# A change to a kernel

A Trainium2 kernel in Tile. Each change is traced through the code before it is run; then its result is given, and at the end why.

## The inputs

From the reference program:

~~~python
kernel_name = 'mk_macaron_d2_jaxref_r8_69f16f'
~~~

The reference program's inputs, by name, type and shape:

~~~text
L0_attn_x: float32 [16, 256, 128]
L0_attn_w_qkv: float32 [384, 128]
L0_attn_w_proj: float32 [128, 128]
L0_ffn_W_r: float32 [128, 128]
L0_ffn_W_k: float32 [128, 128]
L0_ffn_W_v: float32 [128, 128]
L0_ffn_mu_r: float32 [128]
L0_ffn_mu_k: float32 [128]
L1_attn_Wq: float32 [128, 128]
L1_attn_bq: float32 [128]
L1_attn_Wk: float32 [128, 128]
L1_attn_Wv: float32 [128, 128]
L1_attn_bv: float32 [128]
L1_attn_Wo: float32 [128, 128]
L1_attn_bo: float32 [128]
L1_attn_lna_w: float32 [128]
L1_attn_lnb_w: float32 [128]
L1_attn_lnc_w: float32 [8]
L1_attn_lnd_w: float32 [8]
L1_attn_lq_w: float32 [8, 8]
L1_attn_lq_b: float32 [8]
L1_attn_lk_w: float32 [8, 8]
L1_attn_lk_b: float32 [8]
L1_attn_lv_w: float32 [8, 8]
L1_attn_lv_b: float32 [8]
L1_attn_threshold: float32 []
L1_attn_temp_base: float32 []
L1_attn_factor: float32 []
L1_ffn_Wr: float32 [128, 8]
L1_ffn_br: float32 [8]
L1_ffn_W1: float32 [8, 128, 256]
L1_ffn_b1: float32 [8, 256]
L1_ffn_W2: float32 [8, 256, 128]
L1_ffn_b2: float32 [8, 128]
~~~

## The kernel

This version passes the check below. Parts that the changes do not touch are left out, as marked.

~~~python
from contextlib import ExitStack
import numpy as np
import concourse.bass as bass
import concourse.tile as tile
from concourse import mybir
from concourse._compat import with_exitstack
from concourse.masks import make_causal_mask, make_identity
F32 = mybir.dt.float32
BF16 = mybir.dt.bfloat16
AF = mybir.ActivationFunctionType
ALU = mybir.AluOpType
AX = mybir.AxisListType
PSUM = bass.MemoryType.PSUM
P = 128
B, T, C = 16, 256, 128
NT = B * T // P
TPB = T // P
NBLK = NT // 4
H, HD = 16, 8
NG, GH = 4, 4
VW = HD + 1
NE, FF = 8, 256
NFC = FF // P
LN_EPS = 1e-5
NEG = -1e30
MATS = ["rT", "kT", "vT", "a0vT", "projT", "qT1", "kT1", "vT1", "oT1", "lqT", "lkT", "lvT"]
ROWS = ["bq", "bo", "lnc", "lnd", "lqb", "lkb", "lvb"]
COLS = ["mu_r", "mu_k", "lna", "lnb", "bv"]
@with_exitstack
def macaron_kernel(
# ... lines 31 to 39 left out
    wr_in: bass.AP,
    w1_in: bass.AP,
    b1_in: bass.AP,
    w2_in: bass.AP,
    b2_in: bass.AP,
    out: bass.AP,
):
    nc = tc.nc
    V, S, G, PE = nc.vector, nc.scalar, nc.gpsimd, nc.tensor
    keep = ctx.enter_context(tc.tile_pool(name="keep", bufs=1))
    ps = ctx.enter_context(tc.tile_pool(name="ps", bufs=2, space=PSUM))
    def kept(name, shape, dt=F32):
        return keep.tile(shape, dt, tag=name, name=name)
    def bank(tag, name):
        return ps.tile([P, 512], F32, tag=tag, name=name)
    x = kept("x", [P, NT, C])
    x_src = x_in.rearrange("b (t p) c -> p (b t) c", p=P)
    out_dst = out.rearrange("b (t p) c -> p (b t) c", p=P)
    mats = kept("mats", [P, len(MATS), P])
    cols = kept("cols", [P, len(COLS)])
    nc.scalar.dma_start(cols, cols_in)
    for n in range(NBLK):
        nc.sync.dma_start(x[:, 4 * n : 4 * n + 4, :], x_src[:, 4 * n : 4 * n + 4, :])
    nc.scalar.dma_start(mats[:, 0:3, :], mats_in[:, 0:3, :])
    nc.scalar.dma_start(mats[:, 3:, :], mats_in[:, 3:, :])
    qkpad = kept("qkpad", [P, 2, NG, P])
    nc.scalar.dma_start(qkpad, qkpad_in)
    rows = kept("rows", [P, len(ROWS), P])
    nc.gpsimd.dma_start(rows.rearrange("p r c -> p (r c)"), rows_in.partition_broadcast(P))
    br = kept("br", [P, NE])
    nc.gpsimd.dma_start(br, br_in.partition_broadcast(P))
    scal = kept("scal", [P, 3])
    nc.gpsimd.dma_start(scal, scal_in.partition_broadcast(P))
    wr = kept("wr", [P, NE])
    nc.gpsimd.dma_start(wr, wr_in)
    b1 = kept("b1", [P, NE, NFC])
    nc.gpsimd.dma_start(b1, b1_in)
    b2 = kept("b2", [NE, C])
    nc.gpsimd.dma_start(b2, b2_in)
    w1 = kept("w1", [P, NE, FF])
    nc.sync.dma_start(w1, w1_in.rearrange("e h f -> h e f"))
    w2 = kept("w2", [P, NE, NFC, C])
    for e in range(NE):
        nc.sync.dma_start(w2[:, e], w2_in[e].rearrange("(c p) h -> p c h", p=P))
    mat = {n: mats[:, i, :] for i, n in enumerate(MATS)}
    row = {n: rows[:, i, :] for i, n in enumerate(ROWS)}
    col = {n: cols[:, i : i + 1] for i, n in enumerate(COLS)}
    ident = kept("ident", [P, P])
    make_identity(nc, ident)
    ident_b = kept("ident_b", [P, P], BF16)
    make_identity(nc, ident_b)
    causal_b = kept("causal_b", [P, P], BF16)
    make_causal_mask(nc, causal_b, mask_val=NEG)
    ones = kept("ones", [P, P])
    G.memset(ones, 1.0)
    eps = kept("eps", [P, 1])
    G.memset(eps, LN_EPS)
    m100 = kept("m100", [P, 1])
    G.memset(m100, -100.0)
    pos = kept("pos", [P, TPB])
    G.iota(pos, pattern=[[P, TPB]], base=0, channel_multiplier=1, allow_small_or_imprecise_dtypes=True)
    first = kept("first", [P, NE])
    G.iota(first, pattern=[[-1, NE]], base=NE, channel_multiplier=0, allow_small_or_imprecise_dtypes=True)
    vpad = [kept(f"vpad{i}", [P, TPB, H, 32]) for i in range(2)]
    for a in vpad:
        G.memset(a, 0.0)
        G.memset(a[:, :, :, HD:VW], 1.0)
    big = [kept(f"big{i}", [P, NT, C]) for i in range(5)]
    def norm_stats(pool):
        mv = pool.tile([P, NT, 2], F32, tag="mv", name="mv", bufs=1)
        for t in range(NT):
            st = pool.tile([P, 6], F32, tag="st", name="st", bufs=4)
            V.bn_stats(st, x[:, t, :])
            V.bn_aggr(mv[:, t, :], st)
        rstd = pool.tile([P, NT], F32, tag="rstd", name="rstd", bufs=1)
        S.activation(rstd, mv[:, :, 1], AF.Sqrt, bias=eps[:, 0:1])
        V.reciprocal(rstd, rstd)
        return mv, rstd
    def norm_transposed(pool, stats, t0, n):
        mv, rstd = stats
        xh = pool.tile([P, n, C], F32, tag="xh", name="xh")
        pt = bank("m", "xh_t")
        for i in range(n):
            t = t0 + i
            V.tensor_scalar(
                xh[:, i, :], x[:, t, :], mv[:, t, 0:1], rstd[:, t : t + 1], ALU.subtract, ALU.mult
            )
            PE.transpose(pt[:, i * P : (i + 1) * P], xh[:, i, :], ident)
        return pt
    def ffn0(name):
        with tc.tile_pool(name=name, bufs=2) as wk:
            stats = norm_stats(wk)
            for n in range(NBLK):
                pt = norm_transposed(wk, stats, 4 * n, 4)
                xT = wk.tile([P, 2, T + 1], F32, tag="xT", name="xT")
                G.memset(xT[:, :, 0:1], 0.0)
                S.copy(xT[:, :, 1:], pt.rearrange("p (b t) -> p b t", b=2))
                d = wk.tile([P, 2, T], F32, tag="d", name="d")
                G.tensor_tensor(d, xT[:, :, 1:], xT[:, :, 0:T], ALU.subtract)
                xr = wk.tile([P, 2, T], F32, tag="xr", name="xr")
                xk = wk.tile([P, 2, T], F32, tag="xk", name="xk")
                V.scalar_tensor_tensor(xk, d, col["mu_k"], xT[:, :, 0:T], ALU.mult, ALU.add)
                V.scalar_tensor_tensor(xr, d, col["mu_r"], xT[:, :, 0:T], ALU.mult, ALU.add)
                xr = xr.rearrange("p b t -> p (b t)")
                xk = xk.rearrange("p b t -> p (b t)")
                pk = bank("s", "pk")
                PE.matmul(pk, mat["kT"], xk, start=True, stop=True)
                kr = wk.tile([P, 512], F32, tag="kr", name="kr")
                S.activation(kr, pk, AF.Relu)
                ka = wk.tile([P, 512], F32, tag="ka", name="ka")
                G.tensor_tensor(ka, kr, kr, ALU.mult)
                pr = bank("u", "pr")
                for i in range(4):
                    c = slice(i * P, (i + 1) * P)
                    PE.matmul(pr[:, c], xr[:, c], mat["rT"], start=True, stop=True)
                sg = wk.tile([P, 512], F32, tag="sg", name="sg")
                S.activation(sg, pr, AF.Sigmoid)
                pv = bank("pt", "pv")
                for i in range(4):
                    c = slice(i * P, (i + 1) * P)
                    PE.matmul(pv[:, c], ka[:, c], mat["vT"], start=True, stop=True)
                rv = wk.tile([P, 512], F32, tag="rv", name="rv")
                V.tensor_tensor(rv, pv, sg, ALU.mult)
                xb = x[:, 4 * n : 4 * n + 4, :].rearrange("p t c -> p (t c)")
                V.scalar_tensor_tensor(xb, rv, 0.5, xb, ALU.mult, ALU.add)
    def pipelined(items, stages, lags):
        for i in range(len(items) + lags[-1]):
            for stage, lag in zip(stages, lags):
                if 0 <= i - lag < len(items):
                    stage(items[i - lag])
    def head_out(u, h):
        g, r = (h // GH) % 2, 32 * (h % GH)
        return u[r : r + 32, g * T : (g + 1) * T]
    def turned_back(us):
        pm = bank("m", "u_t")
        for g in range(2):
            for t in range(TPB):
                o = (t * 2 + g) * P
                PE.transpose(pm[:, o : o + P], us[:, g * T + t * P : g * T + (t + 1) * P], ident)
        return pm.rearrange("p (t h w) -> p t h w", t=TPB, w=32)
    def attn0():
        with tc.tile_pool(name="attn0", bufs=2) as wk:
            stats = norm_stats(wk)
            seq, head = {}, {}
            def prepare(b):
                pt = norm_transposed(wk, stats, TPB * b, TPB)
                xT = wk.tile([P, T], F32, tag="xT", name="xT")
                S.copy(xT, pt[:, :T])
                qT = wk.tile([P, NG, T], F32, tag="qT", name="qT")
                kT = wk.tile([P, NG, T], F32, tag="kT", name="kT")
                for w, dst in ((0, qT), (1, kT)):
                    for g in range(0, NG, 2):
                        pq = bank("m", "pq")
                        for i in range(2):
                            PE.matmul(
                                pq[:, i * T : (i + 1) * T], qkpad[:, w, g + i, :], xT, start=True, stop=True
                            )
                        d = dst[:, g : g + 2, :].rearrange("p g t -> p (g t)")
                        if w == 0:
                            S.mul(d, pq, HD**-0.5)
                        else:
                            V.tensor_copy(d, pq)
                pv = bank("m", "pv0")
                for t in range(TPB):
                    c = slice(t * P, (t + 1) * P)
                    PE.matmul(pv[:, c], xT[:, c], mat["a0vT"], start=True, stop=True)
                va = vpad[b % 2]
                V.tensor_copy(
                    va[:, :, :, 0:HD], pv[:, :T].rearrange("p (t h d) -> p t h d", t=TPB, h=H)
                )
                W = H * VW
                v0, v1 = va[:, 0, :, 0:VW], va[:, 1, :, 0:VW]
                psum = bank("m", "psum_v")
                PE.matmul(psum[:, 0:W], ones, v1, start=True, stop=True)
                PE.matmul(psum[:, W : 2 * W], ones, v0, start=True, stop=False)
                PE.matmul(psum[:, W : 2 * W], ones, v1, start=False, stop=True)
                vs = wk.tile([P, 2, H, VW], F32, tag="vs", name="vs")
                S.copy(vs.rearrange("p k h d -> p (k h d)"), psum[:, : 2 * W])
                negm = wk.tile([P, H, TPB], F32, tag="negm", name="negm")
                seq[b] = {"qT": qT, "kT": kT, "va": va, "vs": vs, "negm": negm}
            def scores(item):
                b, h = item
                if b == 0 and h == 0:
                    prepare(0)
                if h == 8 and b + 1 < B:
                    prepare(b + 1)
                if h == 7 and b > 0:
                    finish(b - 1)
                qT, kT, negm = seq[b]["qT"], seq[b]["kT"], seq[b]["negm"]
                g, r = h // GH, 32 * (h % GH)
                rr = slice(r, r + HD)
                s = bank("s", "s0")
                PE.matmul(s[:, 0:P], qT[rr, g, 0:P], kT[rr, g, 0:P], start=True, stop=False)
                PE.matmul(s[:, 0:P], ident_b, causal_b, start=False, stop=True)
                PE.matmul(s[:, P : 3 * P], qT[rr, g, P:T], kT[rr, g, :], start=True, stop=False)
                PE.matmul(s[:, 2 * P : 3 * P], ident_b, causal_b, start=False, stop=True)
                e = wk.tile([P, 3 * P], F32, tag="e", name="e", bufs=3)
                V.tensor_scalar(e, s[:, : 3 * P], -100.0, 100.0, ALU.max, ALU.min)
                V.tensor_reduce(negm[:, h, 0:1], e[:, 0:P], AX.X, ALU.max, negate=True)
                V.tensor_reduce(negm[:, h, 1:2], e[:, P : 3 * P], AX.X, ALU.max, negate=True)
                S.activation(e[:, 0:P], e[:, 0:P], AF.Exp, bias=negm[:, h, 0:1])
                S.activation(e[:, P : 3 * P], e[:, P : 3 * P], AF.Exp, bias=negm[:, h, 1:2])
                head[item] = e
            def turn(item):
                e = head[item]
                pt = bank("pt", "pt0")
                for i in range(3):
                    c = slice(i * P, (i + 1) * P)
                    PE.transpose(pt[:, c], e[:, c], ident)
                eT = wk.tile([P, 3 * P], F32, tag="eT", name="eT", bufs=3)
                S.copy(eT, pt[:, : 3 * P])
                head[item] = eT
            def weigh(item):
                b, h = item
                eT = head.pop(item)
                va = seq[b]["va"]
                if h % 8 == 0:
                    seq[b]["u"] = bank("u", "u0")
                u = head_out(seq[b]["u"], h)
                PE.matmul(u, va[:, 0, h, :], eT[:, 0:T], start=True, stop=False)
                PE.matmul(u[:, P:T], va[:, 1, h, :], eT[:, T:], start=False, stop=True)
                if h % 8 == 7:
                    us = wk.tile([P, 512], F32, tag="us", name="us")
                    V.tensor_copy(us, seq[b]["u"])
                    seq[b]["us"] = us
            def gather(item):
                b, h = item
                if h % 8 < 7:
                    return
                q = seq[b]
                u = turned_back(q["us"])
                hs = slice(h - 7, h + 1)
                if h == 7:
                    q["uf"] = wk.tile([P, TPB, H, VW], F32, tag="uf", name="uf")
                    q["em"] = wk.tile([P, H], F32, tag="em", name="em")
                uf = q["uf"]
                S.activation(q["em"][:, hs], q["negm"][:, hs, 0], AF.Exp, bias=m100[:, 0:1])
                V.tensor_tensor(
                    uf[:, 0, hs], q["vs"][:, 0, hs], q["em"][:, hs].unsqueeze(2).to_broadcast([P, 8, VW]), ALU.mult
                )
                V.tensor_tensor(uf[:, 0, hs], u[:, 0, :, 0:VW], uf[:, 0, hs], ALU.add)
                V.tensor_copy(uf[:, 1, hs], u[:, 1, :, 0:VW])
                if h == H - 1:
                    combine(b)
            def combine(b):
                vs, uf = seq[b]["vs"], seq[b]["uf"]
                full = [P, H, VW]
                r = wk.tile([P, TPB, H], F32, tag="r", name="r")
                V.tensor_scalar(r, uf[:, :, :, HD], 1e-6, None, ALU.add)
                V.reciprocal(r, r)
                for t in range(TPB):
                    G.tensor_tensor(uf[:, t], uf[:, t], r[:, t].unsqueeze(2).to_broadcast(full), ALU.mult)
                    V.scalar_tensor_tensor(
                        uf[:, t].rearrange("p h d -> p (h d)"),
                        vs[:, 1].rearrange("p h d -> p (h d)"),
                        1e-8,
                        uf[:, t].rearrange("p h d -> p (h d)"),
                        ALU.mult,
                        ALU.add,
                    )
                V.reciprocal(r, uf[:, :, :, HD])
                o = wk.tile([P, TPB, H, HD], F32, tag="o", name="o")
                V.tensor_tensor(
                    o, uf[:, :, :, 0:HD], r.unsqueeze(3).to_broadcast([P, TPB, H, HD]), ALU.mult
                )
                seq[b] = o
            def finish(b):
                o = seq.pop(b).rearrange("p t h d -> p t (h d)")
                po = bank("m", "po")
                for t in range(TPB):
                    PE.transpose(po[:, t * P : (t + 1) * P], o[:, t, :], ident)
                oT = wk.tile([P, T], F32, tag="oT", name="oT")
                S.copy(oT, po[:, :T])
                pp = bank("m", "pp")
                for t in range(TPB):
                    c = slice(t * P, (t + 1) * P)
                    PE.matmul(pp[:, c], oT[:, c], mat["projT"], start=True, stop=True)
                xb = x[:, TPB * b : TPB * (b + 1), :].rearrange("p t c -> p (t c)")
                V.tensor_tensor(xb, pp[:, :T], xb, ALU.add)
            items = [(b, h) for b in range(B) for h in range(H)]
            pipelined(items, (scores, turn, weigh, gather), (0, 2, 3, 5))
            finish(B - 1)
    def moe(name, last):
        with tc.tile_pool(name=name, bufs=2) as wk:
            stats = norm_stats(wk)
            xT = big[0].rearrange("p t c -> p (t c)")
            lg = wk.tile([P, NT, NE], F32, tag="lg", name="lg", bufs=1)
            for n in range(NBLK):
                pt = norm_transposed(wk, stats, 4 * n, 4)
                S.copy(xT[:, n * 512 : (n + 1) * 512], pt)
                pl = bank("u", "pl")
                for i in range(4):
# ... lines 332 to 342 left out
            def wide(a):
                return a.unsqueeze(2).to_broadcast(full)
            def temp(tag, shape):
                return wk.tile(shape, F32, tag=tag, name=tag, bufs=1)
            def top(tag, v):
                mx = temp(tag + "m", [P, NT])
                V.tensor_reduce(mx, v, AX.X, ALU.max)
                sel = temp(tag + "s", full)
                V.tensor_tensor(sel, v, wide(mx), ALU.is_equal)
                V.tensor_tensor(sel, sel, first.unsqueeze(1).to_broadcast(full), ALU.mult)
                at = temp(tag + "a", [P, NT])
                V.tensor_reduce(at, sel, AX.X, ALU.max)
                V.tensor_tensor(sel, sel, wide(at), ALU.is_equal)
                return mx, sel
# ... lines 357 to 372 left out
            for n in range(NBLK):
# ... lines 374 to 378 left out
                gT = wk.tile([NE, 512], F32, tag="gT", name="gT")
                S.copy(gT, pg[0:NE, :])
                pb = bank("m", "pb")
                for i in range(4):
                    c = slice(i * P, (i + 1) * P)
                    PE.matmul(pb[:, c], gT[:, c], b2, start=True, stop=True)
                xb = x[:, 4 * n : 4 * n + 4, :].rearrange("p t c -> p (t c)")
                V.tensor_tensor(xb, pb, xb, ALU.add)
                hidden = {}
                def up(e):
                    hT = wk.tile([P, NFC, 512], F32, tag="hT", name="hT", bufs=3)
                    for f, tag in ((0, "s"), (1, "u")):
                        ph = bank(tag, "ph")
                        PE.matmul(
                            ph, w1[:, e, f * P : (f + 1) * P], xT[:, n * 512 : (n + 1) * 512], start=True, stop=True
                        )
                        if f == 0:
                            S.activation(hT[:, f, :], ph, AF.Relu, bias=b1[:, e, f : f + 1])
                        else:
                            V.tensor_scalar(hT[:, f, :], ph, b1[:, e, f : f + 1], 0.0, ALU.add, ALU.max)
                    hidden[e] = hT
                def down(e):
# ... lines 401 to 416 left out
    def attn1():
# ... lines 418 to 422 left out
        with tc.tile_pool(name="attn1", bufs=2) as wk, tc.tile_pool(name="attn1k", bufs=1) as kp:
            def small(name, shape):
                return kp.tile(shape, F32, tag=name, name=name)
            def two(r):
                return r.unsqueeze(1).to_broadcast([P, TPB, P])
            def tiles(a, b):
                return a[:, TPB * b : TPB * (b + 1), :]
            def grouped(a):
                return a.rearrange("p t (h d) -> p (t h) d", d=HD)
# ... lines 432 to 438 left out
            def center_heads(pp, bias_row, dst, b, sums):
                raw = wk.tile([P, TPB, C], F32, tag="raw", name="raw")
                V.tensor_tensor(raw, pp[:, :T].rearrange("p (t c) -> p t c", t=TPB), two(bias_row), ALU.add)
                mean = wk.tile([P, TPB * H], F32, tag="mean", name="mean")
# ... lines 443 to 448 left out
                sq = wk.tile([P, TPB, C], F32, tag="sq", name="sq")
# ... lines 450 to 453 left out
            def to_rstd(a):
                S.activation(a, a, AF.Sqrt, bias=eps[:, 0:1], scale=1.0 / HD)
                V.reciprocal(a, a)
            def project_q(b):
# ... lines 458 to 460 left out
                qcT = wk.tile([P, T], F32, tag="qcT", name="qcT")
# ... lines 462 to 482 left out
            with tc.tile_pool(name="attn1p", bufs=2) as prep:
                stats = norm_stats(prep)
                for b in range(B):
                    pt = norm_transposed(prep, stats, TPB * b, TPB)
                    xa = prep.tile([P, T], F32, tag="xa", name="xa")
                    xbt = prep.tile([P, T], F32, tag="xbt", name="xbt")
                    S.activation(xa, pt[:, :T], AF.Copy, scale=col["lna"])
                    V.tensor_scalar(xbt, pt[:, :T], col["lnb"], None, ALU.mult)
                    pq = bank("s", "pq1")
                    for t in range(TPB):
                        c = slice(t * P, (t + 1) * P)
                        PE.matmul(pq[:, c], xa[:, c], mat["qT1"], start=True, stop=True)
                    for t in range(TPB):
                        V.scalar_tensor_tensor(
                            qcur[:, TPB * b + t, :], pq[:, t * P : (t + 1) * P], sc, bqs, ALU.mult, ALU.add
                        )
                    pk = bank("u", "pk1")
                    PE.matmul(pk[:, 0:T], mat["kT1"], xbt, start=True, stop=True)
                    PE.matmul(pk[:, T : 2 * T], mat["vT1"], xbt, start=True, stop=True)
                    kT = prep.tile([P, T], F32, tag="kT1", name="kT1")
                    S.mul(kT, pk[:, 0:T], sc)
                    vT = prep.tile([P, T], F32, tag="vT1", name="vT1")
                    S.activation(vT, pk[:, T : 2 * T], AF.Identity, bias=col["bv"])
                    pp = bank("pt", "pp1")
                    for t in range(TPB):
                        c = slice(t * P, (t + 1) * P)
                        PE.matmul(pp[:, c], kT[:, c], mat["lkT"], start=True, stop=True)
                    pv = bank("s", "pv1")
# ... lines 511 to 528 left out
            dsum = small("dsum", [P, 2, B])
            state = {"in_win": None, "mask": None, "done": None, "not_done": None}
            def iteration(it):
                with tc.tile_pool(name=f"attn1_{it}", bufs=2) as ip:
                    rounds(it, ip)
            def rounds(it, ip):
                to_rstd(ssq)
                seq, head = {}, {}
                in_win, mask = state["in_win"], state["mask"]
                def prepare(b):
                    va = vpad[b % 2]
                    tq = ip.tile([P, TPB, C], F32, tag="tq", name="tq")
                    V.tensor_tensor(
                        grouped(tq),
                        grouped(tiles(cq, b)),
                        ssq[:, TPB * H * b : TPB * H * (b + 1)].unsqueeze(2).to_broadcast(grp),
                        ALU.mult,
                    )
                    G.tensor_tensor(
                        qpad[:, :, :, 0:HD],
                        tq.rearrange("p t (h d) -> p t h d", h=H),
                        two(wq[:, it, :]).rearrange("p t (h d) -> p t h d", h=H),
                        ALU.mult,
                    )
                    G.tensor_copy(
                        kpad[:, :, :, 0:HD], tiles(sk, b).rearrange("p t (h d) -> p t h d", h=H)
                    )
                    G.tensor_copy(
                        va[:, :, :, 0:HD], tiles(vp, b).rearrange("p t (h d) -> p t h d", h=H)
                    )
                    if mask is not None:
                        G.tensor_copy(
                            kpad[:, :, :, HD : HD + 1].rearrange("p t h o -> p t (h o)"),
                            mask.unsqueeze(2).to_broadcast([P, TPB, H]),
                        )
                    qT = ip.tile([P, NG, T], F32, tag="qT", name="qT")
                    kT = ip.tile([P, NG, T], F32, tag="kT", name="kT")
                    for src, dst, copy in ((qpad, qT, S.copy), (kpad, kT, V.tensor_copy)):
                        src = src.rearrange("p t h w -> p t (h w)")
                        for g in range(0, NG, 2):
                            pm = bank("m", "pad_t")
                            for i in range(2):
                                for t in range(TPB):
                                    o = i * T + t * P
                                    PE.transpose(
                                        pm[:, o : o + P], src[:, t, (g + i) * P : (g + i + 1) * P], ident
                                    )
                            copy(dst[:, g : g + 2, :].rearrange("p g t -> p (g t)"), pm)
                    seq[b] = {"qT": qT, "kT": kT, "va": va}
                def scores(item):
                    b, h = item
                    if b == 0 and h == 0:
                        prepare(0)
                    if h == 9 and b + 1 < B:
                        prepare(b + 1)
                    if h == 7 and b > 0:
                        finish(b - 1)
                    qT, kT = seq[b]["qT"], seq[b]["kT"]
                    g, r = h // GH, 32 * (h % GH)
                    rr = slice(r, r + HD + 1)
                    s = bank("s", "s1")
                    for t in range(TPB):
                        PE.matmul(
                            s[:, t * T : (t + 1) * T], qT[rr, g, t * P : (t + 1) * P], kT[rr, g, :], start=True, stop=True
                        )
                    negm = ip.tile([P, TPB], F32, tag="negm", name="negm", bufs=4)
                    V.tensor_reduce(
                        negm, s.rearrange("p (t k) -> p t k", t=TPB), AX.X, ALU.max, negate=True
                    )
                    e = ip.tile([P, TPB, T], F32, tag="e", name="e", bufs=3)
                    for t in range(TPB):
                        S.activation(
                            e[:, t, :], s[:, t * T : (t + 1) * T], AF.Exp, bias=negm[:, t : t + 1]
                        )
                    head[item] = e
                def turn(item):
                    e = head[item]
                    pt = bank("pt", "pt1")
                    eT = ip.tile([P, TPB, TPB, P], F32, tag="eT", name="eT")
                    for k in range(TPB):
                        for t in range(TPB):
                            o = (k * TPB + t) * P
                            PE.transpose(pt[:, o : o + P], e[:, t, k * P : (k + 1) * P], ident)
                    dst = eT.rearrange("p k t q -> p (k t q)")
                    if item[1] % 2:
                        V.tensor_copy(dst, pt)
                    else:
                        S.copy(dst, pt)
                    head[item] = eT
                def weigh(item):
                    b, h = item
                    eT = head.pop(item)
                    if h % 8 == 0:
                        seq[b]["u"] = bank("u", "u1")
                    u = head_out(seq[b]["u"], h)
                    for k in range(TPB):
                        PE.matmul(
                            u, seq[b]["va"][:, k, h, :], eT[:, k].rearrange("p t q -> p (t q)"), start=(k == 0), stop=(k == TPB - 1)
                        )
                    if h % 8 == 7:
                        us = ip.tile([P, 512], F32, tag="us", name="us")
                        V.tensor_copy(us, seq[b]["u"])
                        seq[b]["us"] = us
                def gather(item):
                    b, h = item
                    if h % 8 < 7:
                        return
                    u = turned_back(seq[b]["us"])
                    if h == 7:
                        if it == 0:
                            o = tiles(out0, b)
                        elif it == 1:
                            o = tiles(out1, b)
                        else:
                            o = ip.tile([P, TPB, C], F32, tag="o2", name="o2")
                        seq[b]["o"] = o
                    o = seq[b]["o"]
                    rec = ip.tile([P, TPB, 8], F32, tag="rec", name="rec")
                    V.reciprocal(rec, u[:, :, :, HD])
                    if in_win is not None:
                        V.tensor_tensor(rec, rec, in_win.unsqueeze(2).to_broadcast([P, TPB, 8]), ALU.mult)
                    V.tensor_tensor(
                        o.rearrange("p t (h d) -> p t h d", h=H)[:, :, h - 7 : h + 1],
                        u[:, :, :, 0:HD],
                        rec.unsqueeze(3).to_broadcast([P, TPB, 8, HD]),
                        ALU.mult,
                    )
                    if h == H - 1:
                        update(b, o)
                def update(b, o):
                    seq[b] = o
                    if it < 2:
                        d = o
                        if it == 1:
                            d = wk.tile([P, TPB, C], F32, tag="sq", name="diff")
                            G.tensor_tensor(d, o, tiles(out0, b), ALU.subtract)
                        V.tensor_reduce(
                            dsum[:, it, b : b + 1],
                            d.rearrange("p t c -> p (t c)"),
                            AX.X,
                            ALU.add,
                            apply_absolute_value=True,
                        )
                        G.tensor_tensor(tiles(qcur, b), tiles(qcur, b), o, ALU.add)
                    else:
                        V.tensor_scalar(o, o, state["not_done"], None, ALU.mult)
                        V.scalar_tensor_tensor(o, tiles(out1, b), state["done"], o, ALU.mult, ALU.add)
                def finish(b):
                    o = seq.pop(b)
                    if it < 2:
                        project_q(b)
                        return
                    po = bank("m", "po1")
                    for t in range(TPB):
                        PE.transpose(po[:, t * P : (t + 1) * P], o[:, t, :], ident)
                    oT = wk.tile([P, T], F32, tag="qcT", name="oT")
                    S.copy(oT, po[:, :T])
                    pp = bank("m", "pp2")
                    for t in range(TPB):
                        c = slice(t * P, (t + 1) * P)
                        PE.matmul(pp[:, c], oT[:, c], mat["oT1"], start=True, stop=True)
                    y = wk.tile([P, TPB, C], F32, tag="raw", name="y")
                    V.tensor_tensor(y, pp[:, :T].rearrange("p (t c) -> p t c", t=TPB), two(row["bo"]), ALU.add)
                    G.tensor_tensor(tiles(x, b), tiles(x, b), y, ALU.add)
                items = [(b, h) for b in range(B) for h in range(H)]
                pipelined(items, (scores, turn, weigh, gather), (0, 2, 3, 5))
                finish(B - 1)
            def mean_diff(it):
                tot = small(f"tot{it}", [P, 1])
                V.tensor_reduce(tot, dsum[:, it, :], AX.X, ALU.add)
                pd = bank("m", "pd")
                PE.matmul(pd[:, 0:1], ones, tot, start=True, stop=True)
                diff = small(f"diff{it}", [P, 1])
                V.tensor_scalar(diff, pd[:, 0:1], 1.0 / (B * T * C), None, ALU.mult)
                return diff
            def steps(w):
                def clip(v):
                    return max(lo, min(T, v))
                up = clip(int(np.float32(w) * np.float32(1.1)))
                down = clip(int(np.float32(w) * np.float32(0.9))) if w > lo else clip(w)
                return up, down, clip(w)
            def flags(it, diff):
                big_d, small_d = small(f"big_d{it}", [P, 1]), small(f"small_d{it}", [P, 1])
                V.tensor_scalar(big_d, diff, 0.05, None, ALU.is_gt)
                V.tensor_scalar(small_d, diff, 0.001, None, ALU.is_lt)
                return big_d, small_d
            def set_window(it, cw):
                in_win, mask = small(f"in_win{it}", [P, TPB]), small(f"mask{it}", [P, TPB])
                V.tensor_scalar(in_win, pos, cw, None, ALU.is_lt)
                V.tensor_scalar(mask, in_win, -1.0, -NEG, ALU.add, ALU.mult)
                state["in_win"], state["mask"] = in_win, mask
# ... lines 720 to 736 left out
            for w in sorted({up, down, same}):
                u2, d2, s2 = steps(w)
                V.tensor_scalar(is_w, cw1, float(w), None, ALU.is_equal)
                V.tensor_scalar(part, large1, float(u2 - s2), float(s2), ALU.mult, ALU.add)
                V.scalar_tensor_tensor(part, small1, float(d2 - s2), part, ALU.mult, ALU.add)
                V.scalar_tensor_tensor(cw2, part, is_w, cw2, ALU.mult, ALU.add)
            set_window(2, cw2)
            iteration(2)
    ffn0("ffn0a")
    attn0()
    ffn0("ffn0b")
    moe("moe_a", last=False)
    attn1()
    moe("moe_b", last=True)
def _laid_out(i):
    f32 = np.float32
    g = {k: np.asarray(v) for k, v in i.items()}
    def per_head(w):
        m = np.zeros((C, C), f32)
        for h in range(H):
            m[h * HD : (h + 1) * HD, h * HD : (h + 1) * HD] = w.T
        return m
# ... lines 759 to 765 left out
    qkpad = np.zeros((C, 2, NG, GH, 32), f32)
    for w in range(2):
        qkpad[:, w, :, :, :HD] = wqkv[w].T.reshape(C, NG, GH, HD)
    rows = {
        "bq": g["L1_attn_bq"], "bo": g["L1_attn_bo"],
        "lnc": np.tile(g["L1_attn_lnc_w"], H), "lnd": np.tile(g["L1_attn_lnd_w"], H),
        "lqb": np.tile(g["L1_attn_lq_b"], H), "lkb": np.tile(g["L1_attn_lk_b"], H), "lvb": np.tile(g["L1_attn_lv_b"], H),
# ... lines 773 to 791 left out
def kernel(**inputs):
# ... lines 793 to 796 left out
    for name, a in _laid_out(inputs).items():
        a = np.ascontiguousarray(a)
        arrays[f"in_{name}"] = a
        args.append(nc.dram_tensor(f"in_{name}", a.shape, mybir.dt.from_np(a.dtype), kind="ExternalInput").ap())
    args.append(nc.dram_tensor("out", (B, T, C), F32, kind="ExternalOutput").ap())
# ... lines 802 to 806 left out
~~~

## The check

Each version is built for the chip and then run in the instruction-level simulator with its race detector on. The run must end, and the outputs must be finite and agree with the reference within bounds. A version can fail by a data race, a semaphore race, a deadlock, NaN or inf, wrong values, a read of memory that it has not written, or a refusal by the build. The simulator fills memory that was never written with NaN and refuses most reads of bytes that still belong to an earlier tile. Tile gives a tile its slot at its first write; tiles of one tag take their slots in the order in which the code first writes them, while other ready work may be reordered; a deadlock over slots is found when the kernel is built.

## Change 1, to the kernel above

~~~diff
--- before.py
+++ after.py
@@ -47,11 +47,12 @@
     nc = tc.nc
     V, S, G, PE = nc.vector, nc.scalar, nc.gpsimd, nc.tensor
     keep = ctx.enter_context(tc.tile_pool(name="keep", bufs=1))
-    ps = ctx.enter_context(tc.tile_pool(name="ps", bufs=2, space=PSUM))
+    ps = ctx.enter_context(tc.tile_pool(name="ps", bufs=1, space=PSUM))
+    banks = {"s": 4, "pt": 2, "u": 1, "m": 1}
     def kept(name, shape, dt=F32):
         return keep.tile(shape, dt, tag=name, name=name)
     def bank(tag, name):
-        return ps.tile([P, 512], F32, tag=tag, name=name)
+        return ps.tile([P, 512], F32, tag=tag, name=name, bufs=banks[tag])
     x = kept("x", [P, NT, C])
     x_src = x_in.rearrange("b (t p) c -> p (b t) c", p=P)
     out_dst = out.rearrange("b (t p) c -> p (b t) c", p=P)
@@ -62,8 +63,6 @@
         nc.sync.dma_start(x[:, 4 * n : 4 * n + 4, :], x_src[:, 4 * n : 4 * n + 4, :])
     nc.scalar.dma_start(mats[:, 0:3, :], mats_in[:, 0:3, :])
     nc.scalar.dma_start(mats[:, 3:, :], mats_in[:, 3:, :])
-    qkpad = kept("qkpad", [P, 2, NG, P])
-    nc.scalar.dma_start(qkpad, qkpad_in)
     rows = kept("rows", [P, len(ROWS), P])
     nc.gpsimd.dma_start(rows.rearrange("p r c -> p (r c)"), rows_in.partition_broadcast(P))
     br = kept("br", [P, NE])
@@ -76,11 +75,6 @@
     nc.gpsimd.dma_start(b1, b1_in)
     b2 = kept("b2", [NE, C])
     nc.gpsimd.dma_start(b2, b2_in)
-    w1 = kept("w1", [P, NE, FF])
-    nc.sync.dma_start(w1, w1_in.rearrange("e h f -> h e f"))
-    w2 = kept("w2", [P, NE, NFC, C])
-    for e in range(NE):
-        nc.sync.dma_start(w2[:, e], w2_in[e].rearrange("(c p) h -> p c h", p=P))
     mat = {n: mats[:, i, :] for i, n in enumerate(MATS)}
     row = {n: rows[:, i, :] for i, n in enumerate(ROWS)}
     col = {n: cols[:, i : i + 1] for i, n in enumerate(COLS)}
@@ -105,6 +99,15 @@
         G.memset(a, 0.0)
         G.memset(a[:, :, :, HD:VW], 1.0)
     big = [kept(f"big{i}", [P, NT, C]) for i in range(5)]
+    qkpad = big[4][:, 0 : 2 * NG, :].rearrange("p (w g) c -> p w g c", w=2)
+    nc.scalar.dma_start(qkpad, qkpad_in)
+    w1 = big[1][:, 0 : NE * NFC, :].rearrange("p (e c) f -> p e (c f)", e=NE)
+    w2 = big[1][:, NE * NFC :, :].rearrange("p (e c) h -> p e c h", e=NE)
+    def load_experts():
+        for e in range(NE):
+            nc.sync.dma_start(w1[:, e], w1_in[e])
+            nc.sync.dma_start(w2[:, e], w2_in[e].rearrange("(c p) h -> p c h", p=P))
+    load_experts()
     def norm_stats(pool):
         mv = pool.tile([P, NT, 2], F32, tag="mv", name="mv", bufs=1)
         for t in range(NT):
@@ -148,7 +151,7 @@
                 S.activation(kr, pk, AF.Relu)
                 ka = wk.tile([P, 512], F32, tag="ka", name="ka")
                 G.tensor_tensor(ka, kr, kr, ALU.mult)
-                pr = bank("u", "pr")
+                pr = bank("s", "pr")
                 for i in range(4):
                     c = slice(i * P, (i + 1) * P)
                     PE.matmul(pr[:, c], xr[:, c], mat["rT"], start=True, stop=True)
@@ -167,6 +170,22 @@
             for stage, lag in zip(stages, lags):
                 if 0 <= i - lag < len(items):
                     stage(items[i - lag])
+    def attend(scores, soften, turn, weigh, gather):
+        items = [(b, g) for b in range(B) for g in range(NG)]
+        def at(i):
+            return items[i] if 0 <= i < len(items) else None
+        for i in range(len(items) + 3):
+            if at(i):
+                scores(at(i))
+            if at(i - 2):
+                weigh(at(i - 2))
+            for j in range(GH):
+                if at(i):
+                    soften(at(i), j)
+                if at(i - 1):
+                    turn(at(i - 1), j)
+            if at(i - 3):
+                gather(at(i - 3))
     def head_out(u, h):
         g, r = (h // GH) % 2, 32 * (h % GH)
         return u[r : r + 32, g * T : (g + 1) * T]
@@ -180,7 +199,7 @@
     def attn0():
         with tc.tile_pool(name="attn0", bufs=2) as wk:
             stats = norm_stats(wk)
-            seq, head = {}, {}
+            seq, rows_of, cols_of = {}, {}, {}
             def prepare(b):
                 pt = norm_transposed(wk, stats, TPB * b, TPB)
                 xT = wk.tile([P, T], F32, tag="xT", name="xT")
@@ -218,58 +237,67 @@
                 negm = wk.tile([P, H, TPB], F32, tag="negm", name="negm")
                 seq[b] = {"qT": qT, "kT": kT, "va": va, "vs": vs, "negm": negm}
             def scores(item):
-                b, h = item
-                if b == 0 and h == 0:
+                b, g = item
+                if b == 0 and g == 0:
                     prepare(0)
-                if h == 8 and b + 1 < B:
+                if g == 2 and b + 1 < B:
                     prepare(b + 1)
-                if h == 7 and b > 0:
-                    finish(b - 1)
-                qT, kT, negm = seq[b]["qT"], seq[b]["kT"], seq[b]["negm"]
-                g, r = h // GH, 32 * (h % GH)
-                rr = slice(r, r + HD)
-                s = bank("s", "s0")
-                PE.matmul(s[:, 0:P], qT[rr, g, 0:P], kT[rr, g, 0:P], start=True, stop=False)
-                PE.matmul(s[:, 0:P], ident_b, causal_b, start=False, stop=True)
-                PE.matmul(s[:, P : 3 * P], qT[rr, g, P:T], kT[rr, g, :], start=True, stop=False)
-                PE.matmul(s[:, 2 * P : 3 * P], ident_b, causal_b, start=False, stop=True)
-                e = wk.tile([P, 3 * P], F32, tag="e", name="e", bufs=3)
+                qT, kT = seq[b]["qT"], seq[b]["kT"]
+                ss = [bank("s", "s0") for _ in range(GH)]
+                for o, n, q in ((0, P, 0), (P, T, P)):
+                    for j, s in enumerate(ss):
+                        r = slice(32 * j, 32 * j + HD)
+                        PE.matmul(s[:, o : o + n], qT[r, g, q : q + P], kT[r, g, 0:n], start=True, stop=False)
+                    for s in ss:
+                        PE.matmul(s[:, o + n - P : o + n], ident_b, causal_b, start=False, stop=True)
+                for j, s in enumerate(ss):
+                    rows_of[b, GH * g + j] = s
+            def soften(item, j):
+                b, h = item[0], GH * item[1] + j
+                s, negm = rows_of[b, h], seq[b]["negm"]
+                e = wk.tile([P, 3 * P], F32, tag="e", name="e", bufs=6)
                 V.tensor_scalar(e, s[:, : 3 * P], -100.0, 100.0, ALU.max, ALU.min)
                 V.tensor_reduce(negm[:, h, 0:1], e[:, 0:P], AX.X, ALU.max, negate=True)
                 V.tensor_reduce(negm[:, h, 1:2], e[:, P : 3 * P], AX.X, ALU.max, negate=True)
                 S.activation(e[:, 0:P], e[:, 0:P], AF.Exp, bias=negm[:, h, 0:1])
                 S.activation(e[:, P : 3 * P], e[:, P : 3 * P], AF.Exp, bias=negm[:, h, 1:2])
-                head[item] = e
-            def turn(item):
-                e = head[item]
+                rows_of[b, h] = e
+            def turn(item, j):
+                b, h = item[0], GH * item[1] + j
+                e = rows_of.pop((b, h))
                 pt = bank("pt", "pt0")
                 for i in range(3):
                     c = slice(i * P, (i + 1) * P)
                     PE.transpose(pt[:, c], e[:, c], ident)
-                eT = wk.tile([P, 3 * P], F32, tag="eT", name="eT", bufs=3)
+                eT = wk.tile([P, 3 * P], F32, tag="eT", name="eT", bufs=6)
                 S.copy(eT, pt[:, : 3 * P])
-                head[item] = eT
+                cols_of[b, h] = eT
             def weigh(item):
-                b, h = item
-                eT = head.pop(item)
+                b, g = item
                 va = seq[b]["va"]
-                if h % 8 == 0:
+                if g % 2 == 0:
                     seq[b]["u"] = bank("u", "u0")
-                u = head_out(seq[b]["u"], h)
-                PE.matmul(u, va[:, 0, h, :], eT[:, 0:T], start=True, stop=False)
-                PE.matmul(u[:, P:T], va[:, 1, h, :], eT[:, T:], start=False, stop=True)
-                if h % 8 == 7:
+                heads = range(GH * g, GH * (g + 1))
+                for h in heads:
+                    u = head_out(seq[b]["u"], h)
+                    PE.matmul(u, va[:, 0, h, :], cols_of[b, h][:, 0:T], start=True, stop=False)
+                for h in heads:
+                    u = head_out(seq[b]["u"], h)
+                    PE.matmul(u[:, P:T], va[:, 1, h, :], cols_of.pop((b, h))[:, T:], start=False, stop=True)
+                if g % 2 == 1:
                     us = wk.tile([P, 512], F32, tag="us", name="us")
                     V.tensor_copy(us, seq[b]["u"])
                     seq[b]["us"] = us
             def gather(item):
-                b, h = item
-                if h % 8 < 7:
+                b, g = item
+                if g == 0 and b > 0:
+                    finish(b - 1)
+                if g % 2 == 0:
                     return
                 q = seq[b]
                 u = turned_back(q["us"])
-                hs = slice(h - 7, h + 1)
-                if h == 7:
+                hs = slice(GH * (g - 1), GH * (g + 1))
+                if g == 1:
                     q["uf"] = wk.tile([P, TPB, H, VW], F32, tag="uf", name="uf")
                     q["em"] = wk.tile([P, H], F32, tag="em", name="em")
                 uf = q["uf"]
@@ -279,7 +307,7 @@
                 )
                 V.tensor_tensor(uf[:, 0, hs], u[:, 0, :, 0:VW], uf[:, 0, hs], ALU.add)
                 V.tensor_copy(uf[:, 1, hs], u[:, 1, :, 0:VW])
-                if h == H - 1:
+                if g == NG - 1:
                     combine(b)
             def combine(b):
                 vs, uf = seq[b]["vs"], seq[b]["uf"]
@@ -316,8 +344,7 @@
                     PE.matmul(pp[:, c], oT[:, c], mat["projT"], start=True, stop=True)
                 xb = x[:, TPB * b : TPB * (b + 1), :].rearrange("p t c -> p (t c)")
                 V.tensor_tensor(xb, pp[:, :T], xb, ALU.add)
-            items = [(b, h) for b in range(B) for h in range(H)]
-            pipelined(items, (scores, turn, weigh, gather), (0, 2, 3, 5))
+            attend(scores, soften, turn, weigh, gather)
             finish(B - 1)
     def moe(name, last):
         with tc.tile_pool(name=name, bufs=2) as wk:
@@ -387,8 +414,8 @@
                 hidden = {}
                 def up(e):
                     hT = wk.tile([P, NFC, 512], F32, tag="hT", name="hT", bufs=3)
-                    for f, tag in ((0, "s"), (1, "u")):
-                        ph = bank(tag, "ph")
+                    for f in range(NFC):
+                        ph = bank("s", "ph")
                         PE.matmul(
                             ph, w1[:, e, f * P : (f + 1) * P], xT[:, n * 512 : (n + 1) * 512], start=True, stop=True
                         )
@@ -496,7 +523,7 @@
                         V.scalar_tensor_tensor(
                             qcur[:, TPB * b + t, :], pq[:, t * P : (t + 1) * P], sc, bqs, ALU.mult, ALU.add
                         )
-                    pk = bank("u", "pk1")
+                    pk = bank("s", "pk1")
                     PE.matmul(pk[:, 0:T], mat["kT1"], xbt, start=True, stop=True)
                     PE.matmul(pk[:, T : 2 * T], mat["vT1"], xbt, start=True, stop=True)
                     kT = prep.tile([P, T], F32, tag="kT1", name="kT1")
@@ -533,7 +560,7 @@
                     rounds(it, ip)
             def rounds(it, ip):
                 to_rstd(ssq)
-                seq, head = {}, {}
+                seq, rows_of, cols_of = {}, {}, {}
                 in_win, mask = state["in_win"], state["mask"]
                 def prepare(b):
                     va = vpad[b % 2]
@@ -576,65 +603,72 @@
                             copy(dst[:, g : g + 2, :].rearrange("p g t -> p (g t)"), pm)
                     seq[b] = {"qT": qT, "kT": kT, "va": va}
                 def scores(item):
-                    b, h = item
-                    if b == 0 and h == 0:
+                    b, g = item
+                    if b == 0 and g == 0:
                         prepare(0)
-                    if h == 9 and b + 1 < B:
+                    if g == 2 and b + 1 < B:
                         prepare(b + 1)
-                    if h == 7 and b > 0:
-                        finish(b - 1)
                     qT, kT = seq[b]["qT"], seq[b]["kT"]
-                    g, r = h // GH, 32 * (h % GH)
-                    rr = slice(r, r + HD + 1)
-                    s = bank("s", "s1")
+                    ss = [bank("s", "s1") for _ in range(GH)]
                     for t in range(TPB):
-                        PE.matmul(
-                            s[:, t * T : (t + 1) * T], qT[rr, g, t * P : (t + 1) * P], kT[rr, g, :], start=True, stop=True
-                        )
-                    negm = ip.tile([P, TPB], F32, tag="negm", name="negm", bufs=4)
+                        for j, s in enumerate(ss):
+                            r = slice(32 * j, 32 * j + HD + 1)
+                            PE.matmul(
+                                s[:, t * T : (t + 1) * T], qT[r, g, t * P : (t + 1) * P], kT[r, g, :], start=True, stop=True
+                            )
+                    for j, s in enumerate(ss):
+                        rows_of[b, GH * g + j] = s
+                def soften(item, j):
+                    b, h = item[0], GH * item[1] + j
+                    s = rows_of[b, h]
+                    negm = ip.tile([P, TPB], F32, tag="negm", name="negm", bufs=8)
                     V.tensor_reduce(
                         negm, s.rearrange("p (t k) -> p t k", t=TPB), AX.X, ALU.max, negate=True
                     )
-                    e = ip.tile([P, TPB, T], F32, tag="e", name="e", bufs=3)
+                    e = ip.tile([P, TPB, T], F32, tag="e", name="e", bufs=5)
                     for t in range(TPB):
-                        S.activation(
-                            e[:, t, :], s[:, t * T : (t + 1) * T], AF.Exp, bias=negm[:, t : t + 1]
-                        )
-                    head[item] = e
-                def turn(item):
-                    e = head[item]
+                        S.activation(e[:, t, :], s[:, t * T : (t + 1) * T], AF.Exp, bias=negm[:, t : t + 1])
+                    rows_of[b, h] = e
+                def turn(item, j):
+                    b, h = item[0], GH * item[1] + j
+                    e = rows_of.pop((b, h))
                     pt = bank("pt", "pt1")
-                    eT = ip.tile([P, TPB, TPB, P], F32, tag="eT", name="eT")
+                    eT = ip.tile([P, TPB, T], F32, tag="eT", name="eT", bufs=5)
                     for k in range(TPB):
                         for t in range(TPB):
                             o = (k * TPB + t) * P
                             PE.transpose(pt[:, o : o + P], e[:, t, k * P : (k + 1) * P], ident)
-                    dst = eT.rearrange("p k t q -> p (k t q)")
-                    if item[1] % 2:
+                    dst = eT.rearrange("p k q -> p (k q)")
+                    if j == 3:
                         V.tensor_copy(dst, pt)
                     else:
                         S.copy(dst, pt)
-                    head[item] = eT
+                    cols_of[b, h] = eT
                 def weigh(item):
-                    b, h = item
-                    eT = head.pop(item)
-                    if h % 8 == 0:
+                    b, g = item
+                    va = seq[b]["va"]
+                    if g % 2 == 0:
                         seq[b]["u"] = bank("u", "u1")
-                    u = head_out(seq[b]["u"], h)
+                    heads = range(GH * g, GH * (g + 1))
                     for k in range(TPB):
-                        PE.matmul(
-                            u, seq[b]["va"][:, k, h, :], eT[:, k].rearrange("p t q -> p (t q)"), start=(k == 0), stop=(k == TPB - 1)
-                        )
-                    if h % 8 == 7:
-                        us = ip.tile([P, 512], F32, tag="us", name="us")
+                        for h in heads:
+                            PE.matmul(
+                                head_out(seq[b]["u"], h), va[:, k, h, :], cols_of[b, h][:, k, :], start=(k == 0), stop=(k == TPB - 1)
+                            )
+                    for h in heads:
+                        del cols_of[b, h]
+                    if g % 2 == 1:
+                        us = ip.tile([P, 512], F32, tag="us", name="us", bufs=1)
                         V.tensor_copy(us, seq[b]["u"])
                         seq[b]["us"] = us
                 def gather(item):
-                    b, h = item
-                    if h % 8 < 7:
+                    b, g = item
+                    if g == 0 and b > 0:
+                        finish(b - 1)
+                    if g % 2 == 0:
                         return
                     u = turned_back(seq[b]["us"])
-                    if h == 7:
+                    if g == 1:
                         if it == 0:
                             o = tiles(out0, b)
                         elif it == 1:
@@ -648,12 +682,12 @@
                     if in_win is not None:
                         V.tensor_tensor(rec, rec, in_win.unsqueeze(2).to_broadcast([P, TPB, 8]), ALU.mult)
                     V.tensor_tensor(
-                        o.rearrange("p t (h d) -> p t h d", h=H)[:, :, h - 7 : h + 1],
+                        o.rearrange("p t (h d) -> p t h d", h=H)[:, :, GH * (g - 1) : GH * (g + 1)],
                         u[:, :, :, 0:HD],
                         rec.unsqueeze(3).to_broadcast([P, TPB, 8, HD]),
                         ALU.mult,
                     )
-                    if h == H - 1:
+                    if g == NG - 1:
                         update(b, o)
                 def update(b, o):
                     seq[b] = o
@@ -690,8 +724,7 @@
                     y = wk.tile([P, TPB, C], F32, tag="raw", name="y")
                     V.tensor_tensor(y, pp[:, :T].rearrange("p (t c) -> p t c", t=TPB), two(row["bo"]), ALU.add)
                     G.tensor_tensor(tiles(x, b), tiles(x, b), y, ALU.add)
-                items = [(b, h) for b in range(B) for h in range(H)]
-                pipelined(items, (scores, turn, weigh, gather), (0, 2, 3, 5))
+                attend(scores, soften, turn, weigh, gather)
                 finish(B - 1)
             def mean_diff(it):
                 tot = small(f"tot{it}", [P, 1])
@@ -741,6 +774,7 @@
                 V.scalar_tensor_tensor(part, small1, float(d2 - s2), part, ALU.mult, ALU.add)
                 V.scalar_tensor_tensor(cw2, part, is_w, cw2, ALU.mult, ALU.add)
             set_window(2, cw2)
+            load_experts()
             iteration(2)
     ffn0("ffn0a")
     attn0()
~~~

### Trace

1. The hunks in order.
   - `ps` goes to `bufs=1`, with a per-tag count `banks = {"s": 4, "pt": 2, "u": 1, "m": 1}`.
   - `qkpad`, `w1` and `w2` lose their own tiles and become views of `big[4]` and `big[1]`; `w1` and `w2` are loaded by DMA through `load_experts`.
   - ffn0's `pr` moves from tag "u" to "s".
   - A new driver, `attend`, walks items (b, g) of four heads with lags 0, 1, 2, 3.
   - attn0's `scores`, `soften`, `turn`, `weigh` and `gather` are regrouped; `e` and `eT` get 6 slots; `finish` moves into `gather`.
   - moe's `ph` is always tag "s"; attn1's `pk1` is tag "s".
   - attn1's rounds get the same regrouping, with `e` and `eT` at 5 slots, `negm` at 8 and `us` at 1.
   - A second `load_experts()` comes before `iteration(2)`.

2. PSUM space: each tile is [128, 512] fp32, 2 KiB per partition, one bank. 4 + 2 + 1 + 1 = 8 banks, and the Trainium skill's PSUM page gives 8 per partition. It fits exactly.

3. Views. `big[i]` is [128, 32, 128]. `w1` takes rows 0 to 15 as 8 experts of 2 x 128 = 256 columns, which matches `w1_in[e]` of [128, 256]. `w2` takes rows 16 to 31 as [128, 8, 2, 128]. `qkpad` takes rows 0 to 7 of `big[4]` as [128, 2, 4, 128]. Shapes agree, and the first loads precede the printed reads. Which of the `big` buffers attn1 uses, and when, is partly in lines left out (418 to 422), so nothing is claimed about the reload.

4. SBUF. The keep pool drops 4 KiB + 8 KiB + 8 KiB per partition. attn1 adds two `e` slots (4 KiB) and three `eT` slots (6 KiB), and loses one `us` (2 KiB). attn0 adds three `e` and three `eT` of 1.5 KiB each, 9 KiB. All growth is smaller than the 20 KiB freed.

5. Do the four interleaved score groups collide? The operands start at partitions 32j, so they are different row tiles. Each writes its own `ss[j]`, a separate bank, and the PSUM page forbids only different row tiles in one bank at once. The causal matmul covers all rows and comes later on PE. Within a bank, the second `start=True` at columns P:3P clears bits only; the finished 0:P data stays, and the causal add lands on 2P:3P, whose bits the group has just set. This is sound.

6. `weigh`: four heads in one bank at quadrants 32j, all with K = 128. Each `start=True` clears only its own bank x quadrant, so `u[:, P:T]` accumulates with its bits still set. For odd g the clear leaves the even group's finished columns alone. Accumulation closes.

7. `e` and `eT` slots. At iteration i four `e` from i-1 are live. `soften(i,0)` makes five, then `turn(i-1,0)` frees one, and so on: a peak of 5 against 6 in attn0 and 5 in attn1. For `eT`, `weigh(i-2)` frees four before `turn(i-1, j)` makes four. The "s" banks of item i reuse those read by `soften` in iteration i-1. No cycle there.

8. Lifetimes across sequences in attn0 need iteration numbers. Item (b, g) has index 4b+g. `if g == 2 and b + 1 < B: prepare(b + 1)` runs in `scores` at iteration 4b+2. `gather` of (b, 3) runs at 4b+3+3 = 4b+6, and `combine(b)` inside it. `prepare(b+2)` is called by `scores` of (b+1, 2), at 4(b+1)+2 = 4b+6 as well. In `attend`, `scores(at(i))` comes first and `gather(at(i - 3))` last. For b = 0 at i = 6: `prepare(2)` is written before `gather((0, 3))`.

9. Which tiles of sequence 0 must be gone when `prepare(2)` writes?
   - `qT` and `kT`: last read by `scores((0,3))` at i = 3. Free.
   - `vpad[0]`: last read by `weigh((0,3))` at i = 5. Written earlier, so the dependency points backwards.
   - `negm`: the third tile is first written by `soften((2,0))` at i = 8, after the gather at i = 6. Free in time.
   - `vs`: `wk.tile([P, 2, H, VW], F32, tag="vs", name="vs")` has the pool's `bufs=2`. Tiles 0 and 1 hold both slots. `prepare(2)` first writes tile 2 by `S.copy(vs.rearrange(...), psum[:, : 2 * W])`.

10. Is `vs` of sequence 0 still needed then? Yes. `gather((0,3))` reads `q["vs"][:, 0, hs]` for heads 8 to 15, and `combine(0)` reads `vs[:, 1]`. Both come after `prepare(2)` in code. So the copy into the third `vs` waits for a release that needs `combine(0)`.

11. Could reordering run `gather((0,3))` first? It begins with `turned_back(q["us"])`, whose `pm = bank("m", "u_t")` uses tag "m", now one slot. The preceding "m" tile in code is `psum_v` of `prepare(2)`. That bank is released only after the `S.copy` into `vs`. Tiles of one tag take slots in code order, so `pm` cannot pass `psum_v`. The chain is: copy into `vs`(2) waits for `vs`(0); `vs`(0) waits for `combine(0)`; `combine(0)` needs `uf` built from `u` in `pm`; `pm` waits for `psum_v`; `psum_v` waits for the copy. The circle is closed on every schedule.

12. Check against the old timing, to make sure the count is right. Previously `gather` of (b, 15) came at 16b+20 and `prepare(b+2)` at 16(b+1)+8 = 16b+24, so the release preceded the third write. The new lag of 3 groups of four heads, with `prepare` still at mid sequence, moves the gather to after it. At i = 2, `prepare(1)` takes the second slot without waiting, so i = 6 is the first block.

13. The rest, briefly. attn1's `prepare` makes no `vs`; its `qT` and `kT` are done by then and `va` by `weigh` at 4b+5. attn0's `finish(b-1)` at 4b+3 follows `combine(b-1)` at 4b+2, so `seq` holds `o`. `project_q`, `center_heads`, `down` and part of moe are left out; whether they hold two "m" tiles at once is not judged.

14. Weighing: arithmetic, accumulation bits and space all close. The slot circle through `vs` (2 slots) and "m" (1 slot) at i = 6 of attn0 is certain on every order and is met when the schedule is built, before any value is computed. The forecast is a deadlock over slots.

Verdict before the run: it deadlocks (chance of passing: 4 in 100).

### Result

The version deadlocked.

~~~text
DeadlockException: Deadlock detected!
Tile xh_2332 (needed by I-2334, InstTensorScalarPtr from kernel.py::127) is waiting for a slot of tag 'xh' (without tag= or offset=, a tile's tag is its name) of pool 'attn0' (bufs=2); all of that tag's slots are held by xh_1560, xh_1946.
Tile u_t_1288 (needed by I-1289, InstMatmult from kernel.py::197) is waiting for a slot of tag 'm' of pool 'ps' (bufs=1); all of that tag's slots are held by psum_v_1204.
Tile vs_1208 (needed by I-1209, InstTensorCopy from kernel.py::236) is waiting for a slot of tag 'vs' (without tag= or offset=, a tile's tag is its name) of pool 'attn0' (bufs=2); all of that tag's slots are held by vs_701, vs_850.
Tile us_1510 (needed by I-1511, InstTensorCopy from kernel.py::289) is waiting for a slot of tag 'us' (without tag= or offset=, a tile's tag is its name) of pool 'attn0' (bufs=2); all of that tag's slots are held by us_1124, us_1335.
Tile u0_1617 (needed by I-1618, InstMatmult from kernel.py::283) is waiting for a slot of tag 'u' of pool 'ps' (bufs=1); all of that tag's slots are held by u0_1414.
Tile eT_1660 (needed by I-1661, InstTensorCopy from kernel.py::273) is waiting for a slot of tag 'eT' (without tag= or offset=, a tile's tag is its name) of pool 'attn0' (bufs=6); all of that tag's slots are held by eT_1522, eT_1534, eT_1546, eT_1558, eT_1636, eT_1648.
Tile pt0_1729 (needed by I-1730, InstMatmult from kernel.py::271) is waiting for a slot of tag 'pt' of pool 'ps' (bufs=2); all of that tag's slots are held by pt0_1656, pt0_1668.
Tile e_1747 (needed by I-1748, InstTensorScalarPtr from kernel.py::259) is waiting for a slot of tag 'e' (without tag= or offset=, a tile's tag is its name) of pool 'attn0' (bufs=6); all of that tag's slots are held by e_1626, e_1638, e_1650, e_1662, e_1723, e_1735.
If the tiles on a line above must be live at the same time, raise bufs= for their tag or give some of them another tag.
  line 836, in kernel: with tile.TileContext(nc) as tc:
~~~

## Trying a fix

Steps 8 to 11 found this fault: `vs_1208` waits on `vs_701` and `vs_850`, while `u_t_1288` waits on `psum_v_1204`. The repair provides a third `vs` slot, because three sequences overlap; this keeps the new group order and the single "m" bank.

~~~diff
--- before.py
+++ after.py
@@ -233,5 +233,5 @@
                 PE.matmul(psum[:, W : 2 * W], ones, v0, start=True, stop=False)
                 PE.matmul(psum[:, W : 2 * W], ones, v1, start=False, stop=True)
-                vs = wk.tile([P, 2, H, VW], F32, tag="vs", name="vs")
+                vs = wk.tile([P, 2, H, VW], F32, tag="vs", name="vs", bufs=3)
                 S.copy(vs.rearrange("p k h d -> p (k h d)"), psum[:, : 2 * W])
                 negm = wk.tile([P, H, TPB], F32, tag="negm", name="negm")
~~~

The fourth `vs` is written by `prepare(3)` at iteration 10, after `combine(0)` at iteration 6, so `psum_v` is always released before `turned_back` asks for "m". The extra slot costs 1,152 bytes per partition, well inside the space freed. `negm`, `uf`, `us` and `o` fit two slots. The remaining risk is a hidden fault in left-out lines that share the single "m" bank, or in the reload into `big[1]`. Chance of passing: 83 in 100.

The patched version passed the check.

The run confirms that a third `vs` slot cures the deadlock and that no second fault lay behind it for the check; the patched version was not run on a chip. It adds no ordering and keeps the grouped heads, the lags and the single "m" bank. It gives up 1,152 bytes per partition in attn0. `negm`, `uf`, `us` and `o` passed with two slots, as forecast, and no other printed place shows the same slip.

## Why change 1 failed

The deciding rule is that tiles of one tag get their slots in the code order of their first writes and keep them until their last access, here the read in `combine`, has run. The check's description gives the order, and the message shows the held slots.

In the kernel before the change the gather of head 15 ran at 16b+20, before `prepare(b + 2)` at 16b+24, so two `vs` slots were enough.

On a chip. The build stops while the instructions are being ordered, so no program exists and nothing reaches a chip.

The trace in hindsight. The forecast was right, and by the real cause. Steps 8 to 11 decided it. Recounted, 4b+6 on both sides, 16b+20 against 16b+24, the `e` peak of 5 and the 20 KiB freed all hold. The patched version shows that, with `vs` widened alone, the remaining changes meet the check. That settles the open doubts in steps 3 and 13 about the reload into `big[1]` and the "m" tiles in left-out lines, as far as the simulator goes. Those two steps rested on unseen lines and said so. It also bears out step 9, which found `negm` free in time with its two slots.

To carry over. When a software pipeline is regrouped, recompute for each tile that lives across stages whether its last reader now comes, in code order, after the first write that needs its slot. If it does, ask whether that reader, or anything it depends on, also needs a slot of any tag, in SBUF or PSUM, that cannot come free until that write has run.
